# A change to a kernel

A Trainium2 kernel in raw Bass. Each change is traced through the code before it is run; then its result is given, and at the end why.

## The inputs

From the reference program:

~~~python
kernel_name = 'mk_cond_resid_d4_seqx_r2_ed1a04'
~~~

The reference program's inputs, by name, type and shape:

~~~text
x: float32 [2, 2048, 512]
itok_B_0_2: int32 [2]
condB_zX: float32 [2]
condB_zY: float32 [2]
condB_zR: float32 [2]
itok_B_0_6: int32 [2]
condB_tauraws: float32 [2]
cond_256: float32 [2, 128]
condB_bn2: float32 [2]
cond_1024: float32 [2, 512]
L0_cond_W1: float32 [512, 128]
L0_cond_b1: float32 [128]
L0_cond_v: float32 [128]
L2_cond_down_w: float32 [8, 512, 128]
L2_cond_down_b: float32 [8, 128]
L2_cond_up_w: float32 [8, 128, 512]
L2_cond_up_b: float32 [8, 512]
L2_cond_ln_g: float32 [8, 512]
L2_cond_ln_b: float32 [8, 512]
L3_cond_tau_ctx: float32 []
L3_cond_Wg: float32 [512, 1024]
L3_cond_bg: float32 [512]
L3_cond_Wn1: float32 [128, 512]
L3_cond_bn1: float32 [128]
L3_cond_Wsoma: float32 [512, 512]
L3_cond_bsoma: float32 [512]
L3_cond_Wtemp: float32 [512, 512]
L3_cond_btemp: float32 [512]
L3_cond_Wout: float32 [512, 512]
L3_cond_gamma: float32 [512]
L3_cond_beta: float32 [512]
~~~

## The kernel

This version passes the check below. Parts that the changes do not touch are left out, as marked.

~~~python
import math
from contextlib import ExitStack
import concourse.bass as bass
from concourse import mybir
F32 = mybir.dt.float32
F32R = mybir.dt.float32r
I32 = mybir.dt.int32
ALU = mybir.AluOpType
ACT = mybir.ActivationFunctionType
AX = mybir.AxisListType
P = 128
B, T, E = 2, 2048, 512
A = 128
KE = E // P
NT = T // P
GT = 4
GN = GT * P
NG = NT // GT
GROUPS = B * NG
LAST = GROUPS - 1
NEG = -1e30
EPS = 1e-5
# ... lines 23 to 29 stand in the diff
                  wtemp, btemp, wout, gamma, beta, out):
    ctx = ExitStack()
    with ctx:
        def sb(name, shape, dt=F32, stack=ctx):
            return stack.enter_context(nc.sbuf_tensor(name, shape, dt))
        def sem(name):
            return ctx.enter_context(nc.semaphore(name))
        beside_dram = nc.dram_tensor("beside_scratch", (B, T + 2, E), F32, kind="Internal").ap()
        local_dram = nc.dram_tensor("local_scratch", (B, T, E), F32, kind="Internal").ap()
        rows_dram = nc.dram_tensor("rows_scratch", (B, 2, E), F32, kind="Internal").ap()
        ident = sb("ident", [P, P])
        consts = sb("consts", [P, 4])
        taus = sb("taus", [P, 3])
        alpha = sb("alpha", [P, 3])
        blend_sb = sb("blend_sb", [P, 2, KE])
        blend_w = sb("blend_w", [P, 2, KE])
        blend_t = sb("blend_t", [P, 3, KE])
# ... lines 47 to 52 left out
        shift_cols = sb("shift_cols", [P, B, KE])
        up_cols = sb("up_cols", [P, B, KE])
        ids = sb("ids", [1, B], I32)
# ... lines 56 to 60 left out
        wg_raw, wg_h = staged("wg_h", [P, 2 * KE, E])
        wg_st, wg_l = staged("wg_l", [P, 2 * KE, E])
        wn1_h = sb("wn1_h", [P, KE, A], F32R)
        wn1_st, wn1_l = staged("wn1_l", [P, KE, A])
        dw = sb("dw", [P, B, KE, A])
        uw = sb("uw", [P, B, E])
        xr = sb("xr", [P, 2, GT, E])
# ... lines 68 to 80 left out
        bank = [ctx.enter_context(nc.psum_tensor(f"bank{i}", [P, 512], F32)) for i in range(8)]
        params_in = sem("params_in")
        lw_in = [sem(f"lw_in{b}") for b in range(B)]
        cols_in = sem("cols_in")
        rows_out = sem("rows_out")
        def load_adapter(sp, b, pid):
            one = bass.ds(pid, 1)
            sp.dma_start(dw[:, b], down_w[one].rearrange("o (k p) a -> p (o k) a", p=P)).then_inc(lw_in[b], 16)
            sp.dma_start(uw[:, b], up_w[one].rearrange("o a e -> (o a) e")).then_inc(lw_in[b], 16)
# ... lines 90 to 98 left out
        with s2:
            def sb2(name, shape, dt=F32):
                return sb(name, shape, dt, s2)
            x2b0 = sb2("x2b0", [P, GT, E])
            wide = sb2("wide", [P, KE, GN])
            tr = sb2("tr", [P, 2, 2, GN])
            soma = sb2("soma", [P, KE, GN])
            ws_h = sb2("ws_h", [P, KE, E], F32R)
            ws_st, ws_l = staged("ws_l", [P, KE, E], s2)
            wt_h = sb2("wt_h", [P, KE, E], F32R)
            wt_st, wt_l = staged("wt_l", [P, KE, E], s2)
            mod = sb2("mod", [P, 2, GN])
            wgb = sb2("wgb", [P, 2, GN])
            wo_h = sb2("wo_h", [P, KE, E], F32R)
# ... lines 113 to 124 stand in the diff
        hb = (hb0, hb1)
        junk = hb0[:]
        pairs = ((xh, xl), (th, tl))
        def x3_pair(g):
            return pairs[g % 2]
        def x2_of(q):
            return xr[:, q] if q < 2 else (x2b0, x2b1)[q % 2][:]
        def trace_pair(g):
            return pairs[(g + 1) % 2]
        def product_pair(g):
            return pairs[g % 2]
        x2T_mm = sem("x2T_mm")
        x2T_ev = sem("x2T_ev")
        row_add = sem("row_add")
        shift_add = sem("shift_add")
        down_mm = sem("down_mm")
        z_act = sem("z_act")
        up_mm = sem("up_mm")
        y_add = sem("y_add")
        ln_nmu = sem("ln_nmu")
        ln_ss = sem("ln_ss")
# ... lines 146 to 194 left out
        X2T = lambda q: (4, 7, 0, 1) if q else (5, 7, 5, 7)
# ... lines 196 to 200 left out
        with s1:
# ... lines 202 to 273 left out
            params_set = sem("params_set")
            setup_a = sem("setup_a")
# ... lines 276 to 281 left out
            score_use = sem("score_use")
# ... lines 283 to 286 left out
            blog_set = sem("blog_set")
# ... lines 288 to 306 left out
            local_done = sem("local_done")
            beside_done = sem("beside_done")
            n_params = [0]
            with nc.Block() as block:
# ... lines 311 to 322 left out
                def _(sp):
# ... lines 324 to 329 left out
                    def store_beside(n):
                        b, j = n // NG, n % NG
                        sp.wait_ge(beside_done, n + 1)
                        done = beside_out[b][j]
                        sp.dma_start(beside_rows(b, j, 0), x1_of(n)).then_inc(done, 16)
                        if j == 0:
                            sp.dma_start(beside_dram[b:b + 1, 0], xb[1:2, b, 0]).then_inc(done, 16)
                        elif j == NG - 1:
                            sp.dma_start(beside_dram[b:b + 1, T + 1], xb[P - 2:P - 1, b, NT - 1]).then_inc(done, 16)
                    def store_local(n):
                        sp.wait_ge(local_done, n + 1)
                        sp.dma_start(local_rows(n), local_of(n)).then_inc(local_out[n], 16)
                    def load_x2(q):
                        if q == 2:
                            beside_landed(sp, 0, 0)
                        elif q == 3:
                            sp.wait_ge(x1_done, B * NT)
                            sp.wait_ge(local_done, GROUPS)
                            sp.wait_ge(beside_done, GROUPS)
                        else:
                            sp.wait_ge(x3_done, GT * (q - 1))
                        sp.wait_ge(local_out[q], 16)
                        sp.dma_start(x2_of(q), local_rows(q)).then_inc(x2_in, 16)
                    with nc.allow_non_contiguous_dma(reason="small parameters"):
# ... lines 354 to 360 left out
                        sp.dma_start(ids[:], profile.rearrange("(o n) -> o n", o=1)).then_inc(ids_in, 16)
# ... lines 362 to 367 left out
                        for b in range(B):
                            pid = sp.value_load(ids[0:1, b:b + 1], min_val=0, max_val=7)
                            one = bass.ds(pid, 1)
                            sp.dma_start(db_cols[:, b:b + 1], down_b[one, :].rearrange("o p -> p o"))\
                              .then_inc(cols_in, 16)
# ... lines 373 to 376 left out
                            sp.dma_start(up_cols[:, b], up_b[one, :].rearrange("o (k p) -> p (o k)", p=P))\
                              .then_inc(cols_in, 16)
                            sp.dma_start(shift_cols[:, b], ln_b[one, :].rearrange("o (k p) -> p (o k)", p=P))\
                              .then_inc(cols_in, 16)
                            if b == 0:
                                load_adapter(sp, b, pid)
# ... lines 383 to 386 left out
                        sp.dma_start(wn1_st[:], chunks(wn1)).then_inc(w_in[2], 16)
                    sp.wait_ge(rows_set, S_ROWS)
                    for b in range(B):
# ... lines 390 to 415 stand in the diff
                    beside_landed(sp, 1, 1)
                    sp.dma_start(ws_st[:], chunks(wsoma)).then_inc(w2_in[0], 16)
                    store_beside(6)
                    store_local(6)
                    sp.wait_ge(pool_mm, B * NT)
                    sp.dma_start(wo_st[:], chunks(wout)).then_inc(w2_in[2], 16)
                    store_beside(7)
                    store_local(7)
# ... lines 424 to 429 stand in the diff
                            load_x2(g + 3)
                        sp.wait_ge(o_done, GT * g + GT)
                        sp.dma_start(out_v[:, g:g + 1].rearrange("p u c e -> p (u c) e"), xr[:, g % 2])\
                          .then_inc(o_out, 16)
                    for c in range(GT):
                        sp.wait_ge(o_done, GT * LAST + c + 1)
                        sp.dma_start(out_v[:, LAST:LAST + 1, c].rearrange("p u e -> p (u e)"),
                                     xr[:, LAST % 2, c]).then_inc(o_out, 16)
                    sp.wait_ge(o_out, 16 * (GROUPS - 1 + GT))
                @block.gpsimd
                def _(po):
# ... lines 441 to 484 left out
                    def channels(n):
                        xg = x1_of(n)
                        po.wait_ge(x1_done, GT * (n + 1))
                        if n:
                            po.wait_ge(local_done, n)
                        po.tensor_tensor(side[:, :, 1:E - 1], xg[:, :, 0:E - 2], xg[:, :, 2:E], ALU.add)\
                          .then_inc(chan, 1)
# ... lines 492 to 503 stand in the diff
                    def add_after(q):
                        b, j = q // NG, q % NG
                        po.wait_ge(before_add, 16 * (q + 1))
                        beside_landed(po, b, j + 1)
                        po.dma_start(x2_of(q), beside_rows(b, j, 1), accum_op=ALU.add).then_inc(after_add, 16)
                    def weight_low(i, hi, lo, stage):
                        po.wait_ge(w_hi, i + 1)
                        po.tensor_tensor(lo, stage, f32(hi), ALU.subtract).then_inc(w_lo, 1)
                    def weight2_low(n, hi, lo, stage):
                        po.wait_ge(w2_hi, n)
                        po.tensor_tensor(lo, stage, f32(hi), ALU.subtract).then_inc(w2_lo, 1)
                    def add_row(q, i, to, done):
# ... lines 516 to 526 stand in the diff
                    def rstd(ready, ss, eps, rs, n, chain, done, c):
                        po.wait_ge(ready, n + 1)
                        po.tensor_tensor(rs[:, c:c + 1], ss[:, c:c + 1], eps, ALU.add).then_inc(chain, 1)
# ... lines 530 to 551 stand in the diff
                    for g in range(GROUPS):
                        if g + 2 < GROUPS:
                            add_before(g + 2)
# ... lines 555 to 567 stand in the diff
                def _(act):
                    def load(dst, src):
                        act.dma_start(dst, src).then_inc(params_in, 16)
                        n_params[0] += 16
                    with nc.allow_non_contiguous_dma(reason="small parameters"):
                        load(taus[:, 0:1], row(tau_ctx, P))
                        load(taus[:, 1:3], row(tau_raws, P))
# ... lines 575 to 590 left out
                    def weights(b, j):
                        act.wait_ge(wlog_set, NG * b + j + 1)
                        act.activation(wcol[:, b, part(j)], wlog[:, b, part(j)], ACT.Exp).then_inc(wcol_act, 1)
                        if j == 0:
                            act.wait_ge(pool_const, 6)
                        if b > 0:
                            act.wait_ge(g4_mm, NG * (b - 1) + j + 1)
                        at = (Q + 1) * GT * j
                        act.activation(wsel[:, at:at + (Q + 1) * (GT - 1) + 1:Q + 1], wlog[:, b, part(j)],
                                       ACT.Exp).then_inc(wsel_act, 1)
                    def block_exps(b):
                        act.wait_ge(blog_set, b + 1)
                        if b > 0:
                            act.wait_ge(bxT_mm, NG * b)
                        act.activation(bexp[:], blog[:], ACT.Exp).then_inc(bexp_act, 1)
# ... lines 606 to 608 left out
                    def prob_exps(b):
                        for j in range(NG):
                            act.wait_ge(prob_sub, NG * b + j + 1)
                            act.activation(prob[:, part(j)], prob[:, part(j)], ACT.Exp).then_inc(prob_act, 1)
                    def sums_raw(b):
                        act.wait_ge(g4_mm, NG * (b + 1))
                        act.activation(g_raw[:], bank[G4[b]][:], ACT.Copy).then_inc(g_cp, 1)
                    def sums_hi(b):
                        act.wait_ge(rep_mm, b + 1)
                        act.activation(g_hl[:, b], bank[REP[b]][:], ACT.Copy).then_inc(g_hi, 1)
                    def bw_evict(b, j):
# ... lines 620 to 622 left out
                        act.activation(bw_hl[0:64, part(j)].rearrange("k c t -> k (c t)"),
                                       bank[TURNED[b][j]][0:64], ACT.Copy).then_inc(bw_cp, 1)
                    def probT_evict(b, j):
                        act.wait_ge(probT_mm, NG * b + j + 1)
                        act.activation(probT[:, part(j)].rearrange("p c l -> p (c l)"), bank[TURNED[b][j]][:],
                                       ACT.Copy).then_inc(probT_cp, 1)
                    def mix_local(n):
                        b = n // NG
                        act.wait_ge(x1_done, GT * (n + 1))
                        if n < 2:
                            act.wait_ge(masks_set, S_MASKS)
                        elif n >= 4:
                            act.wait_ge(local_out[n - 2], 16)
                        act.activation(local_of(n), x1_of(n), ACT.Identity, bias=coef[:, MID, b:b + 1],
                                       scale=coef[:, NEG_ZR, b:b + 1]).then_inc(mix_u, 1)
                    def scale_beside(n):
                        b = n // NG
                        act.wait_ge(mix_v, n + 1)
                        act.wait_ge(chan, 3 * (n + 1))
                        act.activation(x1_of(n), x1_of(n), ACT.Identity, scale=coef[:, ZY, b:b + 1])\
                           .then_inc(beside_done, 1)
                    def x2_evict(q):
                        if q == 0:
# ... lines 646 to 652 stand in the diff
                           .then_inc(z_act, 1)
                    def ln_moments(q, c):
                        n = GT * q + c + 1
                        act.wait_ge(y_add, n)
                        act.activation(nmu_a[:, c:c + 1], sum_a[:, c:c + 1], ACT.Copy, scale=-1.0 / E)\
                           .then_inc(ln_nmu, 1)
                        act.wait_ge(ln_nmu, n)
                        act.activation(junk, y_t[:, c], ACT.Square, bias=nmu_a[:, c:c + 1],
                                       accum_out=ss_a[:, c:c + 1]).then_inc(ln_ss, 1)
                    def x3_evict(q):
                        xh = x3_pair(q)[0]
                        for k in ks:
# ... lines 665 to 667 left out
                            act.activation(x3f[:, k], bank[X3T(q)[k]][:], ACT.Identity,
                                           bias=shift_cols[:, q // NG, k:k + 1])
                            act.activation(xh[:, k], bank[X3T(q)[k]][:], ACT.Identity,
                                           bias=shift_cols[:, q // NG, k:k + 1]).then_inc(x3T_hi, 1)
                    def n1_gelu(g):
                        act.wait_ge(n1_mm, g + 1)
                        act.activation(nar[:], bank[N1][:], ACT.Gelu, bias=bias_n1[:]).then_inc(n1_act, 1)
# ... lines 675 to 683 left out
                    def keep_ctx(g, k):
                        act.wait_ge(ctx_scan, KE * g + k + 1)
                        act.activation(carry[:, k, 0:1], hb[k % 2][:, GN - 1:GN], ACT.Copy).then_inc(ctx_kept, 1)
# ... lines 687 to 691 left out
                    def keep_traces(g, k):
                        act.wait_ge(tr_scan, 2 * (KE * g + k + 1))
                        act.activation(carry[:, k, 1:3], tr[:, k % 2, :, GN - 1], ACT.Copy).then_inc(carried, 1)
                    def trace_hi(g, k):
# ... lines 696 to 698 left out
                        elif k == 0:
                            act.wait_ge(local_out[GROUPS - 2], 16)
                        act.activation(trace_pair(g)[0][:, k], tr[:, k % 2, 1], ACT.Copy).then_inc(t_hi, 1)
                    def soma_gelu(g, k):
                        act.wait_ge(soma_mm, KE * g + k + 1)
                        act.wait_ge(gated, KE * g + k + 1)
                        act.activation(soma[:, k], bank[SOMA[k]][:], ACT.Gelu,
                                       bias=bias_soma[:, k:k + 1]).then_inc(soma_act, 1)
                    def gate(g, k):
                        act.wait_ge(temp_mm, KE * g + k + 1)
                        act.activation(wide[:, k], bank[TEMP[k]][:], ACT.Tanh,
                                       bias=bias_temp[:, k:k + 1], scale=0.5).then_inc(gate_act, 1)
                    def product_hi(g, k):
                        act.wait_ge(prod, KE * g + k + 1)
                        act.activation(product_pair(g)[0][:, k], wide[:, k], ACT.Copy).then_inc(prod_hi, 1)
                    def out_moments(g, c):
                        n = GT * g + c + 1
                        act.wait_ge(out_mm, n)
                        act.activation(hb1[:], bank[OUT[c]][:], ACT.Identity, accum_out=sum_o[:, c:c + 1])\
                           .then_inc(o_sum, 1)
                        act.wait_ge(o_sum, n)
                        act.activation(nmu_o[:, c:c + 1], sum_o[:, c:c + 1], ACT.Copy, scale=-1.0 / E)\
                           .then_inc(o_nmu, 1)
                        act.wait_ge(o_nmu, n)
                        act.activation(junk, bank[OUT[c]][:], ACT.Square, bias=nmu_o[:, c:c + 1],
                                       accum_out=ss_o[:, c:c + 1]).then_inc(o_ss, 1)
                    def wg_hi(i, hi, stage):
                        act.wait_ge(w_in[i], 16)
                        act.activation(hi, stage, ACT.Copy).then_inc(w_hi, 1)
                    def weight_hi(i, hi, stage):
                        act.wait_ge(w2_in[i], 16)
                        act.activation(hi, stage, ACT.Copy).then_inc(w2_hi, 1)
# ... lines 731 to 740 stand in the diff
                    block_exps(0)
                    sums_raw(0)
                    prob_exps(0)
                    sums_hi(0)
                    for j in range(NG):
                        bw_evict(0, j)
# ... lines 747 to 782 stand in the diff
                    act.activation(gamma_row[:], gamma_row[:], ACT.Copy, scale=SQRT_E).then_inc(rows2_set, 1)
                    act.activation(ln_g_row[:], ln_g_row[:], ACT.Copy, scale=SQRT_E).then_inc(rows2_set, 1)
                    mix_local(4)
# ... lines 786 to 799 stand in the diff
                        adapted = g < LAST
                        n1_gelu(g)
                        keep_ctx(g, 0)
# ... lines 803 to 843 left out
                def _(pe):
# ... lines 845 to 922 left out
                    def pooled(b, c):
# ... lines 924 to 950 left out
                    def by_x3(g, acc, w_h, w_l, off, cols):
                        xh, xl = x3_pair(g)
# ... lines 953 to 1008 left out
                    def front(g):
# ... lines 1010 to 1013 left out
                        xh, xl = x3_pair(g)
# ... lines 1015 to 1019 left out
                        for k in ks:
# ... lines 1021 to 1035 left out
                            by_x3(g, bank[PRE[k]][:], wg_h, wg_l, 0, chunk(k)).then_inc(pre_mm, 1)
# ... lines 1037 to 1045 left out
                    def soma_in(g, k, adapted):
# ... lines 1047 to 1052 left out
                        elif k == 2 and adapted:
                            pe.wait_ge(x2T_ev, KE * (g + 1) + 1)
                        elif k == 2:
                            pe.wait_ge(mod_sig, 2 * g + 2)
                        elif adapted:
                            pe.wait_ge(x2T_ev, KE * (g + 1) + 2)
# ... lines 1059 to 1094 left out
                        block_sums(0, j)
                    weight_sums(0)
                    replicate(0)
                    for j in range(NG):
# ... lines 1099 to 1130 stand in the diff
                        prob_transposes(1, j)
                    pooled(1, 0)
                    pooled(1, 1)
                    x2_transposes(0)
                    pooled(1, 2)
                    pooled(1, 3)
                    down(0)
                    pooled(1, 4)
                    pooled(1, 5)
                    up(0)
                    for c in range(6, 10):
                        pooled(1, c)
                    x3_transposes(0)
                    for c in range(10, NT):
                        pooled(1, c)
# ... lines 1146 to 1163 left out
                def _(ve):
# ... lines 1165 to 1176 left out
                    def param(ins, wait=True):
                        step(ins, "p", params_set)
                        if wait:
                            ve.wait_ge(params_set, n["p"])
# ... lines 1181 to 1215 left out
                    def read_scores(b, j):
                        one, acc = slice(b, b + 1), bank[SCORE[b][j]][:].rearrange("p (c l) -> p c l", c=GT)
                        k = NG * b + j
                        ve.wait_ge(score_mm, k + 1)
                        link(ve.tensor_reduce(bmax[:, b, part(j)], acc, AX.X, ALU.max))
                        ve.tensor_tensor(wlog[:, b, part(j)], bank[COLS][:, part(j)], bmax[:, b, part(j)],
                                         ALU.subtract).then_inc(wlog_set, 1)
                        if b > 0:
                            ve.wait_ge(probT_mm, NG * b)
                        ve.tensor_tensor(prob[:, part(j)], acc, tmask[:, one].broadcast_to([P, GT, P]),
                                         ALU.add).then_inc(score_use, 1)
                        ve.wait_ge(score_use, k + 1)
                        link(ve.tensor_reduce(imax[:, b, part(j)], prob[:, part(j)], AX.X, ALU.max), False)
                    def softmax_in(b):
# ... lines 1230 to 1236 left out
                        ve.tensor_tensor(blog[:], blog[:], across.broadcast_to([P, NT, NT]), ALU.subtract)\
                          .then_inc(blog_set, 1)
# ... lines 1239 to 1248 left out
                    def normalise_out(b):
                        ve.wait_ge(zsum_mm, b + 1)
                        ve.wait_ge(bx_lo, b + 1)
                        z = bank[COLS][:, Q:Q + NT].rearrange("p (o c) -> p o c", o=1)
                        ve.tensor_tensor(bexp[:], bexp[:], z.broadcast_to([P, NT, NT]), ALU.mult).then_inc(norm, 1)
                        ve.wait_ge(norm, b + 1)
                        link(ve.tensor_reduce(zout[:, b], bexp[:], AX.X, ALU.add), False)
# ... lines 1256 to 1261 left out
                    def sums_low(b):
                        ve.wait_ge(g_hi, b + 1)
                        lo = slice(2 * NT, 3 * NT)
                        ve.tensor_tensor(g_hl[lo, b], bank[REP[b]][lo], f32(g_hl[lo, b]), ALU.subtract).then_inc(g_lo, 1)
                    def x1(b, c):
                        n = NT * b + c
                        ve.wait_ge(pool_mm, n + 1)
                        ve.scalar_tensor_tensor(xb[:, b, c], bank[POOLED(b, c)][:], rnorm[:, b, c:c + 1],
                                                xb[:, b, c], ALU.mult, ALU.add).then_inc(x1_done, 1)
                    def by_local(n):
                        s = flat(local_of(n))
                        ve.wait_ge(mix_u, n + 1)
                        ve.tensor_tensor(s, s, flat(x1_of(n)), ALU.mult).then_inc(mix_v, 1)
                    def stencil(n):
                        b = n // NG
                        s = flat(local_of(n))
                        ve.wait_ge(chan, 3 * (n + 1))
                        ve.wait_ge(mix_v, n + 1)
                        ve.scalar_tensor_tensor(s, flat(side), coef[:, ZX, b:b + 1], s, ALU.mult, ALU.add)\
                          .then_inc(local_done, 1)
                    def rows():
                        def made(ins):
                            step(ins, "r", rows_set)
                        ve.wait_ge(rows_in, 16 * 3 * B)
                        made(ve.tensor_tensor(row_s, row_s, row_beta, ALU.add))
# ... lines 1287 to 1293 stand in the diff
                            param(ve.tensor_tensor(blend_t[:, d], blend_sb[:, d], blend_t[:, 2],
# ... lines 1295 to 1316 stand in the diff
                                                ALU.mult, ALU.add, accum_out=sum_a[:, c:c + 1]).then_inc(y_add, 1)
                    def ln_weigh(q, c):
                        if q == 0 and c == 0:
                            ve.wait_ge(rows2_set, 2)
                        ve.wait_ge(ln_ss, GT * q + c + 1)
                        ve.scalar_tensor_tensor(y_t[:, c], y_t[:, c], nmu_a[:, c:c + 1], ln_g_row[:, q // NG],
                                                ALU.add, ALU.mult).then_inc(ln_w, 1)
                    def ln_apply(q, c):
# ... lines 1325 to 1328 left out
                        ve.scalar_tensor_tensor(xr[:, q % 2, c], y_t[:, c], rs_a[:, c:c + 1], x2_of(q)[:, c],
                                                ALU.mult, ALU.add).then_inc(x3_done, 1)
                    def x3_lo(q):
                        xh, xl = x3_pair(q)
                        for k in ks:
                            ve.wait_ge(x3T_hi, KE * q + k + 1)
                            ve.tensor_tensor(xl[:, k], x3f[:, k], f32(xh[:, k]), ALU.subtract).then_inc(x3T_lo, 1)
# ... lines 1336 to 1349 left out
                    def traces(g, k):
# ... lines 1351 to 1353 left out
                        ve.scalar_tensor_tensor(w, w, 1.0, x3f[:, k], ALU.add, ALU.mult).then_inc(gated, 1)
                        ve.wait_ge(gated, KE * g + k + 1)
                        for d in range(2):
                            if k == 0:
                                ve.wait_ge(mod_half, 2 * g + d + 1)
                            ve.scalar_tensor_tensor(t[:, d], w, blend_w[:, d, k:k + 1], mod[:, d],
                                                    ALU.mult, ALU.mult).then_inc(tr_in, 1)
# ... lines 1361 to 1372 left out
                    def trace_lo(g, k):
                        th, tl = trace_pair(g)
                        ve.wait_ge(t_hi, KE * g + k + 1)
                        if g == 0 and k == 0:
                            ve.wait_ge(local_out[GROUPS - 1], 16)
                        ve.tensor_tensor(tl[:, k], tr[:, k % 2, 1], f32(th[:, k]), ALU.subtract)\
                          .then_inc(t_lo, 1)
                    def product(g, k):
                        ve.wait_ge(soma_act, KE * g + k + 1)
                        ve.wait_ge(gate_act, KE * g + k + 1)
                        ve.scalar_tensor_tensor(wide[:, k], wide[:, k], 1.0, soma[:, k], ALU.add, ALU.mult).then_inc(prod, 1)
                    def product_lo(g, k):
                        ph, pl = product_pair(g)
                        ve.wait_ge(prod_hi, KE * g + k + 1)
                        ve.tensor_tensor(pl[:, k], wide[:, k], f32(ph[:, k]), ALU.subtract).then_inc(prod_lo, 1)
                    def out_apply(g, c):
                        t = wgb[:, c % 2]
                        n = GT * g + c + 1
                        if c == 0:
                            ve.wait_ge(shift_add, 16 * (g + 1))
                        ve.wait_ge(o_ss, n)
                        ve.scalar_tensor_tensor(t, bank[OUT[c]][:], nmu_o[:, c:c + 1], gamma_row[:],
                                                ALU.add, ALU.mult).then_inc(o_w, 1)
                        ve.wait_ge(o_w, n)
# ... lines 1397 to 1437 stand in the diff
                    stencil(3)
# ... lines 1439 to 1473 stand in the diff
                    for g in range(GROUPS):
                        adapted = g < LAST
                        logits(g, 0)
# ... lines 1477 to 1561 left out
~~~

## The check

Each version is built for the chip and then run in the instruction-level simulator with its race detector on. The run must end, and the outputs must be finite and agree with the reference within bounds. A version can fail by a data race, a semaphore race, a deadlock, NaN or inf, wrong values, a read of memory that it has not written, or a refusal by the build. The simulator fills memory that was never written with NaN and refuses most reads of bytes that still belong to an earlier tile.

## Change 1, to the kernel above

~~~diff
--- before.py
+++ after.py
@@ -23,7 +23,7 @@
 Q = 32
 N_COEF = 16 * 4
 N_PARAMS = 16 * 10
-S_MASKS, S_ROWS, S_PARAMS = 29, 2, 13
+S_MASKS, S_ROWS, S_PARAMS = 29, 2, 14
 POOL_N = 26
 def build_program(nc, x, xT, ptype, zx, zy, zr, profile, tau_raws, wn2, bn2, blend, w1, b1, v,
                   down_w, down_b, up_w, up_b, ln_g, ln_b, tau_ctx, wg, bg, wn1, bn1, wsoma, bsoma,
@@ -113,12 +113,11 @@
             wo_st, wo_l = staged("wo_l", [P, KE, E], s2)
             th = sb2("th", [P, KE, GN], F32R)
             tl = sb2("tl", [P, KE, GN], F32R)
+            x2b1 = sb2("x2b1", [P, GT, E])
+            xh = sb2("xh", [P, KE, GN], F32R)
+            xl = sb2("xl", [P, KE, GN], F32R)
             hb1 = sb2("hb1", [P, GN])
             wn2_rep = sb2("wn2_rep", [P, 2, P])
-            sb2("between", [P, 1280])
-            xh = sb2("xh", [P, KE, GN], F32R)
-            xl = sb2("xl", [P, KE, GN], F32R)
-            x2b1 = sb2("x2b1", [P, GT, E])
         z = nar
         x3f = soma
         y_t = tr[:].rearrange("p i d n -> p (i d) n")
@@ -390,26 +389,23 @@
                         for i, t in enumerate((row_bu, row_s)):
                             sp.dma_start(rows_dram[b:b + 1, i], t[2 * Q * b:2 * Q * b + 1]).then_inc(rows_out, 16)
                     store_beside(0)
-                    store_beside(1)
                     sp.wait_ge(rows_out, 16 * 2 * B)
                     sp.dma_start(gamma_row[:], row(gamma, P)).then_inc(rows2_in, 16)
                     for b in range(B):
                         pid = sp.value_load(ids[0:1, b:b + 1], min_val=0, max_val=7)
                         sp.dma_start(ln_g_row[:, b], ln_g[bass.ds(pid, 1), :].broadcast_to([P, E]))\
                           .then_inc(rows2_in, 16)
+                    store_beside(1)
                     sp.wait_ge(hid_mm, 2 * NG)
                     sp.dma_start(wg_st[:, 0:KE], chunks(wg)[:, 0:KE]).then_inc(w_in[0], 16)
                     store_beside(2)
+                    store_local(2)
                     sp.dma_start(wg_st[:, KE:], chunks(wg)[:, KE:]).then_inc(w_in[1], 16)
-                    store_local(2)
                     store_beside(3)
+                    load_x2(2)
                     store_local(3)
-                    sp.wait_ge(blog_set, B)
-                    sp.wait_ge(score_use, B * NG)
-                    load_adapter(sp, 1, sp.value_load(ids[0:1, 1:2], min_val=0, max_val=7))
                     store_beside(4)
                     store_local(4)
-                    load_x2(2)
                     store_beside(5)
                     store_local(5)
                     beside_landed(sp, 1, 0)
@@ -424,6 +420,9 @@
                     beside_landed(sp, 1, 2)
                     beside_landed(sp, 1, 3)
                     sp.dma_start(wt_st[:], chunks(wtemp)).then_inc(w2_in[1], 16)
+                    sp.wait_ge(blog_set, B)
+                    sp.wait_ge(score_use, B * NG)
+                    load_adapter(sp, 1, sp.value_load(ids[0:1, 1:2], min_val=0, max_val=7))
                     out_v = out.rearrange("b (u c p) e -> p (b u) c e", p=P, c=GT)
                     for g in range(GROUPS - 1):
                         if g + 3 < GROUPS:
@@ -492,12 +491,17 @@
                         po.tensor_scalar(side[:, :, 0:1], xg[:, :, 1:2], 2.0, None, ALU.mult).then_inc(chan, 1)
                         po.tensor_scalar(side[:, :, E - 1:E], xg[:, :, E - 2:E - 1], 2.0, None, ALU.mult)\
                           .then_inc(chan, 1)
-                    def add_before(q):
-                        b, j = q // NG, q % NG
+                    def add_up_bias(q):
+                        if q == 0:
+                            po.wait_ge(rows_out, 16 * 2 * B)
                         if q < 2:
                             po.wait_ge(local_done, q + 1)
                         else:
                             po.wait_ge(x2_in, 16 * (q - 1))
+                        add_row(q, 0, x2_of(q), row_add)
+                    def add_before(q):
+                        b, j = q // NG, q % NG
+                        po.wait_ge(row_add, 16 * (q + 1))
                         beside_landed(po, b, j - 1)
                         beside_landed(po, b, j)
                         po.dma_start(x2_of(q), beside_rows(b, j, -1), accum_op=ALU.add).then_inc(before_add, 16)
@@ -516,11 +520,6 @@
                         b = q // NG
                         po.dma_start(to, rows_dram[b:b + 1, i].rearrange("(p c) e -> p c e", p=1)
                                      .broadcast_to([P, GT, E]), accum_op=ALU.add).then_inc(done, 16)
-                    def add_up_bias(q):
-                        if q == 0:
-                            po.wait_ge(rows_out, 16 * 2 * B)
-                        po.wait_ge(x2T_mm, KE * q + KE)
-                        add_row(q, 0, x2_of(q), row_add)
                     def add_shift(q):
                         po.wait_ge(x3T_mm, KE * q + KE)
                         add_row(q, 1, xr[:, q % 2], shift_add)
@@ -530,22 +529,24 @@
                         po.wait_ge(chain, n + 1)
                         po.tensor_tensor(rs[:, c:c + 1], rs[:, c:c + 1], NEG_HALF, ALU.pow).then_inc(done, 1)
                     channels(0)
+                    add_up_bias(0)
                     channels(1)
                     add_before(0)
+                    add_up_bias(1)
+                    add_after(0)
                     channels(2)
-                    add_after(0)
                     weight_low(0, wn1_h[:], wn1_l[:], wn1_st[:])
+                    add_before(1)
                     channels(3)
-                    add_before(1)
-                    add_up_bias(0)
+                    add_after(1)
                     weight_low(1, wg_h[:, 0:KE], wg_l[:, 0:KE], wg_st[:, 0:KE])
-                    add_after(1)
-                    weight_low(2, wg_h[:, KE:], wg_l[:, KE:], wg_st[:, KE:])
                     channels(4)
                     for c in range(GT):
                         rstd(ln_ss, ss_a, EPSILON, rs_a, c, ln_p, ln_rs, c)
+                    weight_low(2, wg_h[:, KE:], wg_l[:, KE:], wg_st[:, KE:])
                     channels(5)
                     add_shift(0)
+                    add_up_bias(2)
                     channels(6)
                     channels(7)
                     weight2_low(1, ws_h[:], ws_l[:], ws_st[:])
@@ -555,13 +556,14 @@
                             if g == 0:
                                 weight2_low(2, wo_h[:], wo_l[:], wo_st[:])
                             add_after(g + 2)
+                        if g == 0:
+                            weight2_low(3, wt_h[:], wt_l[:], wt_st[:])
                         if g < LAST:
-                            add_up_bias(g + 1)
-                            if g == 0:
-                                weight2_low(3, wt_h[:], wt_l[:], wt_st[:])
                             for c in range(GT):
                                 rstd(ln_ss, ss_a, EPSILON, rs_a, GT * (g + 1) + c, ln_p, ln_rs, c)
                             add_shift(g + 1)
+                        if g + 3 < GROUPS:
+                            add_up_bias(g + 3)
                         for c in range(GT):
                             rstd(o_ss, ss_o, EPSILON_4, rs_o, GT * g + c, o_p, o_rs, c)
                 @block.scalar
@@ -646,7 +648,8 @@
                             beside_landed(act, 0, 1)
                         for k in ks:
                             act.wait_ge(x2T_mm, KE * q + k + 1)
-                            act.activation(wide[:, k], bank[X2T(q)[k]][:], ACT.Copy).then_inc(x2T_ev, 1)
+                            act.activation(wide[:, k], bank[X2T(q)[k]][:], ACT.Identity,
+                                           bias=up_cols[:, q // NG, k:k + 1]).then_inc(x2T_ev, 1)
                     def relu(q):
                         act.wait_ge(down_mm, q + 1)
                         act.activation(z[:], bank[DOWN(q)][:], ACT.Relu, bias=db_cols[:, q // NG:q // NG + 1])\
@@ -731,10 +734,14 @@
                     act.wait_ge(w1_in, 48)
                     tanh(0, 0)
                     tanh(0, 1)
+                    act.wait_ge(params_in, N_PARAMS)
+                    act.activation(alpha[:], taus[:], ACT.Exp).then_inc(setup_a, 1)
                     tanh(0, 2)
                     weights(0, 0)
                     tanh(0, 3)
                     weights(0, 1)
+                    act.wait_ge(params_set, 3)
+                    act.activation(blend_w[:], blend_t[:, 0:2], ACT.Exp).then_inc(setup_a, 1)
                     weights(0, 2)
                     weights(0, 3)
                     act.wait_ge(pool_const, 7)
@@ -747,36 +754,32 @@
                         probT_evict(0, j)
                     mix_local(0)
                     tanh(1, 0)
-                    act.wait_ge(params_in, N_PARAMS)
-                    act.activation(alpha[:], taus[:], ACT.Exp).then_inc(setup_a, 1)
+                    scale_beside(0)
                     tanh(1, 1)
-                    act.wait_ge(params_set, 3)
-                    act.activation(blend_w[:], blend_t[:, 0:2], ACT.Exp).then_inc(setup_a, 1)
-                    scale_beside(0)
-                    mix_local(1)
                     weights(1, 0)
                     tanh(1, 2)
                     weights(1, 1)
+                    mix_local(1)
                     tanh(1, 3)
+                    weights(1, 2)
                     scale_beside(1)
-                    weights(1, 2)
                     weights(1, 3)
-                    mix_local(2)
                     block_exps(1)
                     prob_exps(1)
                     sums_raw(1)
-                    wg_hi(2, wn1_h[:], wn1_st[:])
-                    scale_beside(2)
                     sums_hi(1)
+                    mix_local(2)
                     for j in range(NG):
                         bw_evict(1, j)
                     for j in range(NG):
                         probT_evict(1, j)
+                    wg_hi(2, wn1_h[:], wn1_st[:])
+                    scale_beside(2)
                     mix_local(3)
+                    act.wait_ge(params_set, S_PARAMS)
+                    x2_evict(0)
+                    scale_beside(3)
                     wg_hi(0, wg_h[:, 0:KE], wg_st[:, 0:KE])
-                    scale_beside(3)
-                    x2_evict(0)
-                    wg_hi(1, wg_h[:, KE:], wg_st[:, KE:])
                     act.wait_ge(cols_in, 16 * 3 * B)
                     relu(0)
                     act.wait_ge(rows2_in, 16 * (1 + B))
@@ -786,14 +789,14 @@
                     for c in range(GT):
                         ln_moments(0, c)
                     scale_beside(4)
+                    wg_hi(1, wg_h[:, KE:], wg_st[:, KE:])
                     mix_local(5)
-                    act.wait_ge(params_set, S_PARAMS)
                     beside_landed(act, 0, 3)
                     x3_evict(0)
                     scale_beside(5)
                     mix_local(6)
+                    scale_beside(6)
                     mix_local(7)
-                    scale_beside(6)
                     weight_hi(0, ws_h[:], ws_st[:])
                     scale_beside(7)
                     for g in range(GROUPS):
@@ -1099,32 +1102,33 @@
                         block_transposes(0, j)
                     for j in range(NG):
                         prob_transposes(0, j)
-                    for c in range(6):
+                    for c in range(4):
                         pooled(0, c)
                     hidden(1, 0)
-                    pooled(0, 6)
-                    pooled(0, 7)
+                    pooled(0, 4)
+                    pooled(0, 5)
                     hidden(1, 1)
                     scores(1, 0)
-                    pooled(0, 8)
+                    pooled(0, 6)
                     hidden(1, 2)
                     scores(1, 1)
-                    pooled(0, 9)
+                    pooled(0, 7)
                     hidden(1, 3)
                     scores(1, 2)
-                    pooled(0, 10)
+                    pooled(0, 8)
                     scores(1, 3)
-                    pooled(0, 11)
                     block_sums(1, 0)
                     block_sums(1, 1)
-                    pooled(0, 12)
+                    pooled(0, 9)
+                    pooled(0, 10)
                     block_sums(1, 2)
+                    pooled(0, 11)
                     block_sums(1, 3)
                     weight_sums(1)
-                    pooled(0, 13)
+                    pooled(0, 12)
                     replicate(1)
-                    pooled(0, 14)
-                    pooled(0, 15)
+                    for c in range(13, NT):
+                        pooled(0, c)
                     for j in range(NG):
                         block_transposes(1, j)
                     for j in range(NG):
@@ -1287,7 +1291,7 @@
                         ve.wait_ge(rows_set, n["r"])
                         made(ve.tensor_tensor(row_s, row_s, row_bu, ALU.subtract))
                         assert n["r"] == S_ROWS, n["r"]
-                    def params_a():
+                    def params_raw():
                         ve.wait_ge(params_in, N_PARAMS)
                         param(ve.tensor_tensor(blend_t[:, 2], blend_sb[:, 0], blend_sb[:, 1], ALU.max))
                         for d in range(2):
@@ -1295,22 +1299,23 @@
                                                        ALU.subtract), False)
                         for t in (bias_n2, bias_g, bias_temp):
                             param(ve.tensor_scalar(t[:], t[:], 0.5, None, ALU.mult), False)
+                    def params_alpha():
                         ve.wait_ge(setup_a, 1)
                         param(ve.tensor_scalar(alpha[:], alpha[:], 1.0, None, ALU.add))
                         param(ve.reciprocal(alpha[:], alpha[:]), False)
-                        ve.wait_ge(cols_in, 16 * 3 * B)
-                        param(ve.tensor_tensor(shift_cols[:], shift_cols[:], up_cols[:], ALU.subtract))
-                    def params_b():
+                    def params_blend():
                         ve.wait_ge(setup_a, 2)
                         param(ve.tensor_tensor(blend_t[:, 2], blend_w[:, 0], blend_w[:, 1], ALU.add))
                         param(ve.reciprocal(blend_t[:, 2], blend_t[:, 2]))
                         for d in range(2):
                             param(ve.scalar_tensor_tensor(blend_w[:, d], blend_w[:, d], 0.5, blend_t[:, 2],
-                                                              ALU.mult, ALU.mult))
+                                                              ALU.mult, ALU.mult), False)
+                    def params_cols():
+                        ve.wait_ge(cols_in, 16 * 3 * B)
+                        param(ve.tensor_tensor(shift_cols[:], shift_cols[:], up_cols[:], ALU.subtract))
+                        param(ve.tensor_scalar(up_cols[:], up_cols[:], -1.0, None, ALU.mult), False)
                     def y_sum(q, c):
                         ve.wait_ge(up_mm, GT * q + c + 1)
-                        if c == 0:
-                            ve.wait_ge(row_add, 16 * (q + 1))
                         if q == 0 and c == 0:
                             beside_landed(ve, 0, 2)
                         ve.scalar_tensor_tensor(y_t[:, c], bank[UP(q)[c]][:], 1.0, x2_of(q)[:, c],
@@ -1397,41 +1402,45 @@
                         ve.wait_ge(o_rs, n)
                         ve.scalar_tensor_tensor(xr[:, g % 2, c], t, rs_o[:, c:c + 1], xr[:, g % 2, c],
                                                 ALU.mult, ALU.add).then_inc(o_done, 1)
-                    for j in range(NG):
-                        read_scores(0, j)
+                    read_scores(0, 0)
+                    params_raw()
+                    read_scores(0, 1)
+                    params_alpha()
+                    read_scores(0, 2)
+                    read_scores(0, 3)
                     softmax_in(0)
                     normalise_out(0)
                     normalise(0)
+                    params_blend()
                     sums_low(0)
+                    params_cols()
+                    rows()
                     for c in range(6):
                         x1(0, c)
-                    rows()
-                    x1(0, 6)
-                    x1(0, 7)
                     by_local(0)
                     stencil(0)
-                    params_a()
+                    x1(0, 6)
                     read_scores(1, 0)
+                    read_scores(1, 1)
+                    x1(0, 7)
+                    by_local(1)
+                    read_scores(1, 2)
                     x1(0, 8)
-                    params_b()
-                    read_scores(1, 1)
+                    stencil(1)
+                    read_scores(1, 3)
+                    softmax_in(1)
                     x1(0, 9)
-                    by_local(1)
-                    stencil(1)
-                    read_scores(1, 2)
                     x1(0, 10)
                     x1(0, 11)
-                    read_scores(1, 3)
-                    softmax_in(1)
+                    normalise_out(1)
                     x1(0, 12)
+                    by_local(2)
                     x1(0, 13)
-                    by_local(2)
-                    normalise_out(1)
+                    sums_low(1)
                     x1(0, 14)
+                    x1(0, 15)
                     stencil(2)
                     normalise(1)
-                    sums_low(1)
-                    x1(0, 15)
                     x1(1, 0)
                     x1(1, 1)
                     by_local(3)
@@ -1439,35 +1448,32 @@
                     x1(1, 2)
                     x1(1, 3)
                     x1(1, 4)
-                    x1(1, 5)
                     for c in range(GT):
                         y_sum(0, c)
+                    x1(1, 5)
                     x1(1, 6)
+                    for c in range(GT):
+                        ln_weigh(0, c)
                     x1(1, 7)
-                    ln_weigh(0, 0)
-                    ln_weigh(0, 1)
-                    x1(1, 8)
-                    ln_weigh(0, 2)
-                    ln_weigh(0, 3)
-                    x1(1, 9)
                     for c in range(GT):
                         ln_apply(0, c)
                     by_local(4)
                     stencil(4)
+                    x1(1, 8)
+                    x1(1, 9)
                     x1(1, 10)
                     x1(1, 11)
+                    x3_lo(0)
                     by_local(5)
-                    stencil(5)
                     x1(1, 12)
                     x1(1, 13)
-                    x3_lo(0)
+                    stencil(5)
                     x1(1, 14)
                     x1(1, 15)
                     by_local(6)
                     stencil(6)
                     by_local(7)
                     stencil(7)
-                    ve.wait_ge(local_done, GROUPS)
                     for d in range(2):
                         ve.tensor_copy(wn2_rep[:, d], wn2_col[:, d:d + 1].broadcast_to([P, P])).then_inc(wn2_set, 1)
                     assert n["p"] == S_PARAMS, n["p"]
~~~

### Trace

1. Diff, hunk by hunk.
 - `S_PARAMS` goes from 13 to 14.
 - In s2, `x2b1` goes before `xh`, the 1280-word pad `between` goes away, and `hb1`, `wn2_rep` move to the end.
 - SP: `store_beside(1)` moves behind the rows2 loads, `load_x2(2)` moves before `store_local(3)`, and `load_adapter(sp, 1, ...)` moves behind the `wt_st` load.
 - GpSimd: `add_up_bias` now precedes `add_before`, and its wait on `x2T_mm` goes.
 - ACT: `x2_evict` gains `bias=up_cols`; setup exps move earlier; mixes, scales and `wg_hi` are reordered.
 - PE: `pooled(0, c)` is reordered around batch 1's hidden and scores.
 - VectorE: the params are split in four, `up_cols` is negated, `y_sum` loses its `row_add` wait, x1 and stencils are reordered, and the `local_done` wait before `wn2_rep` goes.

2. Parameter count. `params_raw` gives 1 + 2 + 3 = 6; `params_alpha` 2, making 8; `params_blend` 1 + 1 + 2, making 12; `params_cols` 2, making 14. The assert `n["p"] == S_PARAMS` holds. ACT's `params_set` 3 still means the max and the two subtracts, because `params_raw` comes first.

3. `up_cols` is read by the `shift_cols` subtract and then overwritten by `tensor_scalar(up_cols[:], up_cols[:], -1.0, ...)`. Is that ordered? The subtract is a `param` with its default wait, to 13, so the overwrite starts after it. ACT waits `params_set` 14 before `x2_evict(0)`, so it reads the negated columns. The last blend products lost their waits but write different columns from one finished sum.

4. Values. x2 now holds up_b before it is transposed, and `x2_evict` adds -up_b per feature, so the down projection sees the plain x2 up to fp32 rounding. `y_sum` still sees x2 + up_b, and x3 and `add_shift` keep their `shift_cols` and `row_s` corrections. The `bias` is a [P, 1] column, a legal ACTIVATE operand.

5. Accumulate chain. `add_up_bias(0)` waits `rows_out` and `local_done` 1; `add_before(0)` waits `row_add` 16; `add_after(0)` waits `before_add` 16. The Trainium skill's DMA page says an accumulate reads its destination and writes it later, so each must wait for the earlier one's semaphore; all three here do. PE's own wait in the x2 transposes is left out. Provided it takes `after_add`, as its place implies, `y_sum` is ordered through `up_mm`, and the lost `row_add` wait is covered.

6. Can `after_add` be met by other increments? The old `add_up_bias(0)` waited `x2T_mm`, which held `add_after(1)` behind the consumer of `add_after(0)`. Now only `channels(2)`, `weight_low(0)`, `add_before(1)` and `channels(3)` lie between, and none waits on `after_add`. Both DMAs are on GpSimd's queue and may overlap. The passing code has the same shape: `add_shift(1)` is issued before `rstd(o_ss...)` of group 0, while VectorE's `out_apply(0, 0)` may still be waiting for `shift_add` 16. That passes, so two same-queue increments pending on one semaphore are not by themselves refused. This point stays the least comfortable. `row_add` is stricter: the wait for 16 precedes issue of the second, 32 the third, 64 the fifth.

7. Layout in KiB. The first eight 8 KiB s2 tensors match the groups of `xb` by their `beside_landed` guards (0 to 64). Then `mod` and `wgb` 64-72, `wo_h` and `wo_l` 72-88, `th` 88-96, `tl` 96-104. Before: `hb1` 2 + `wn2_rep` 1 + `between` 5 = 8, so `xh` was at 112, `xl` at 120, `x2b1` at 128. Now `x2b1` is at 104 and `xh`, `xl` stay at 112 and 120; `hb1` is at 128, `wn2_rep` at 130-131. The total falls by 5 KiB.

8. Who else used those bytes? The s1 declarations are left out. `x2b1` is first written by `load_x2(3)`, behind `x1_done` 32, `local_done` 8 and `beside_done` 8, which covers the stencil input as well as the x1 operands. `wn2_rep` leaves 106, where the old `local_done` wait fits a clash with `side`. At 130 its writer follows x1(1, 15), so pooling is over; a buffer still read by `scale_beside(7)`, `stencil(7)` or an unfinished store could clash, and no printed line puts one there. `hb1`'s first use comes after the setup stream. `x2b0` is still guarded by `beside_landed(sp, 0, 0)`.

9. Deadlock, batch 1 start. PE runs pooled 0-3, hidden(1,0), pooled 4, 5, hidden(1,1), scores(1,0). VectorE does x1 0-5, `by_local(0)` (`mix_u` 1), `stencil(0)` (chan 3), x1 6. ACT's `mix_local(1)` needs x1 7, which needs pooled 7, issued after scores(1,1); that needs tanh(1,1), ahead of it on ACT. Closes.

10. Middle. `mix_local(2)` now follows `sums_hi(1)`, which waits `rep_mm` 2, and VectorE's `by_local(2)` waits for it. `replicate(1)` sits behind pooled 12, before which VectorE has x1 0-11 and `normalise_out(1)`. x1 13 follows `by_local(2)`, and pooled 13 follows `replicate(1)`. No cycle is printed. `sums_low(1)` comes after `by_local(2)`, and its input is made by then.

11. GpSimd and SP. `add_after(0)` needs `store_beside(1)`, so `scale_beside(1)`; ACT reaches it after weights(1,2). `weight_low(0)` needs `wg_hi(2)`, behind `probT_evict(1)`; VectorE meanwhile needs chan 9 from `channels(2)`, issued earlier. `channels(3)` needs `local_done` 3, available. `load_x2(2)` needs `local_out[2]`, and `store_local(2)` is now ahead of it. `mix_local(5)` needs `local_out[3]`, behind it; closes.

12. Up stage: `y_sum(0, c)` now precedes x1(1,5), while PE issues pooled(1,5) before `up(0)`. A cycle would need `UP(0)` to share pooled(1,5)'s bank; the map is left out, and no printed line shows it.

13. Loop, g = 0: `add_up_bias(3)` waits `x2_in` 32 from `load_x2(3)`, which waits only on setup. g = 1: `load_x2(4)` waits `x3_done` 12, group 2, whose `rstd` precedes `add_up_bias(4)` on GpSimd. Last, g = 4: `load_x2(7)` waits 24, group 5, likewise ahead. The adapter load of batch 1 still lies before group 4.

14. Forecast: no certain fault. The riskiest new accesses are the unfenced `after_add` pair and `wn2_rep` at 130 KiB; the first is matched by `shift_add`, the second follows x1(1, 15). The `row_add` waits close the new accumulate order. A pass is expected, with semaphore or data race as the remainder.

Verdict before the run: it passes the check (chance of passing: 70 in 100).

### Result

The version failed with a semaphore race.

~~~text
SemaphoreRace: DVE (I-6547) waits for semaphore $108 shift_add >= 112, which can be met by Pool (I-646) (incremented it to 112) and also by Pool (I-680) (incremented it to 128): on hardware the wait may pass after either.
~~~

## Trying a fix

The DVE line is `out_apply(6, 0)`, which waits for `shift_add` 16 * 7 = 112. Pool's first line is `add_shift(6)`, which raises it to 112; the second is `add_shift(7)`, to 128. Up to `add_shift(6)`, Pool waits for `before_add` of an accumulate issued after the previous shift. At g = 6 neither `add_before` nor `add_after` runs. Formerly `add_up_bias(7)` stood there, and `y_sum(7, 0)` waited for its `row_add`, ahead of `rstd` and `add_shift(7)`. The change moved that bias to g = 4 and dropped that wait, so only `x3T_mm` holds the last shift. While it raises `shift_add` too and the DVE wait is for 112, it must follow either the DVE wait or the counted increments. Waiting for the latter inside `add_shift` needs nothing from VectorE and covers every group. The `row_add` and `before_add` chains keep such waits.

~~~diff
--- before.py
+++ after.py
@@ -522,4 +522,6 @@
                                      .broadcast_to([P, GT, E]), accum_op=ALU.add).then_inc(done, 16)
                     def add_shift(q):
+                        if q:
+                            po.wait_ge(shift_add, 16 * q)
                         po.wait_ge(x3T_mm, KE * q + KE)
                         add_row(q, 1, xr[:, q % 2], shift_add)
~~~

Before `add_shift(7)`, Pool now waits for 112, so the increment to 128 is ordered after all those that the DVE wait counts. The awaited DMA is always issued already and needs no later Pool instruction, so no deadlock cycle is added. No count or space changes. The remaining risk is a second race, in semaphores or in the moved buffers, that this message hid; the printed waits show none. Chance of passing: 84 in 100.

The patched version passed the check.

The run confirms that no race is left that the check reports; it was not run on a chip. The patch cures the fault: it gives up the overlap of `add_shift(6)` with `add_shift(7)`, and the waits for `q` of 1 to 6 repeat order already there. One phrase in the cause goes too far: "only `x3T_mm` holds the last shift" leaves out `ln_ss`, which Pool's preceding `rstd` calls wait for.

## Why change 1 failed

The Trainium skill's DMA page supplies the deciding rule: the engines of one DMA finish independently, so a later DMA's early increments can fill an earlier one's count. A later DMA that raises the same semaphore and that the wait does not count has to come after the wait itself or after the increments that the wait counts.

Before the change, `ln_ss` carried `y_sum`'s `row_add` wait through `rstd` to the last `add_shift`. On SWDGE all 16 engines post, each after its own earlier writes, so that wait also proved the preceding shift landed. That the checker credits the same order is likely.

On a chip the harm is real though timing-dependent (not run): the wait could pass with part of `xr` not yet added.

The trace in hindsight. Step 6 went wrong: "That passes, so two same-queue increments pending on one semaphore are not by themselves refused." It assumed the passing `shift_add` was unprotected. It looked at the first pair only, and not at the changed last iterations.

Step 5 called the lost `row_add` wait covered by `up_mm`. That covers the data of x2, but not the completion order this wait gave `add_shift`. Step 13 ran the loop for deadlock only; g = 5 and g = 6 there show only `rstd` calls, and no DMA, between `add_shift(6)` and `add_shift(7)`.

Step 6 also said that the two `after_add` DMAs "may overlap", which is false. `add_before(1)` is issued after `add_after(0)`, and `add_after(1)` waits `before_add` 32, which by the same SWDGE rule proves `add_after(0)` landed. Step 14 repeated both errors: it called the `after_add` pair unfenced and took `shift_add` as its match. The patched version leaves that pair as it was and passes.

To carry over. When a change moves a DMA or drops a wait for one, check for each counting semaphore what orders DMA k+1 after the wait for DMA k, or after DMA k has landed. Include the last iterations, where guards such as `if g + 3 < GROUPS` drop the DMA that gave the proof.
